# A change to a kernel

A Trainium2 kernel in raw Bass. Each change is traced through the code before it is run; then its result is given, and at the end why.

## The inputs

From the reference program:

~~~python
kernel_name = 'mk_macaron_d4_jaxref_r8_a52e1c'
~~~

The reference program's inputs, by name, type and shape:

~~~text
L0_attn_x: float32 [8, 256, 128]
L0_attn_w_qkv: float32 [128, 384]
L0_attn_w_out: float32 [128, 128]
L0_ffn_wqkv: float32 [2, 128, 1536]
L0_ffn_q_scale: float32 [2, 64]
L0_ffn_k_scale: float32 [2, 64]
L0_ffn_wo: float32 [2, 512, 128]
L0_ffn_ln_g: float32 [2, 128]
L0_ffn_ln_b: float32 [2, 128]
L0_ffn_w1: float32 [2, 128, 682]
L0_ffn_b1: float32 [2, 682]
L0_ffn_w2: float32 [2, 341, 128]
L0_ffn_b2: float32 [2, 128]
L1_attn_w_qkv: float32 [128, 384]
L1_attn_b_qkv: float32 [384]
L1_attn_w_out: float32 [128, 128]
L1_attn_b_out: float32 [128]
L1_ffn_W_fc: float32 [512, 128]
L1_ffn_W_proj: float32 [128, 512]
L2_attn_random_phases: float32 [128]
L2_attn_W_mag: float32 [128, 128]
L2_attn_b_mag: float32 [128]
L2_attn_W_q: float32 [128, 128]
L2_attn_b_q: float32 [128]
L2_attn_ln_g: float32 [512]
L2_attn_ln_b: float32 [512]
L2_attn_W1: float32 [256, 512]
L2_attn_b1: float32 [256]
L2_attn_W2: float32 [128, 256]
L2_attn_b2: float32 [128]
L2_ffn_W: float32 [128, 128]
L2_ffn_b: float32 [128]
L2_ffn_V_r: float32 [128, 32]
L2_ffn_C: float32 [128, 32]
L3_attn_gamma: float32 [128]
L3_attn_w_qkva: float32 [384, 128]
L3_ffn_ln1_g: float32 [128]
L3_ffn_ln1_b: float32 [128]
L3_ffn_ln2_g: float32 [128]
L3_ffn_ln2_b: float32 [128]
L3_ffn_mha_wq: float32 [2, 128, 16, 8]
L3_ffn_mha_bq: float32 [2, 16, 8]
L3_ffn_mha_wk: float32 [2, 128, 16, 8]
L3_ffn_mha_bk: float32 [2, 16, 8]
L3_ffn_mha_wv: float32 [2, 128, 16, 8]
L3_ffn_mha_bv: float32 [2, 16, 8]
L3_ffn_mha_wo: float32 [2, 16, 8, 128]
L3_ffn_mha_bo: float32 [2, 128]
L3_ffn_mha_rw: float32 [128, 2]
L3_ffn_mha_rb: float32 [2]
L3_ffn_ffn_rw: float32 [128, 8]
L3_ffn_ffn_rb: float32 [8]
L3_ffn_fw1: float32 [8, 128, 256]
L3_ffn_fw2: float32 [8, 256, 128]
~~~

## The kernel

This version passes the check below. Parts that the changes do not touch are left out, as marked.

~~~python
from contextlib import ExitStack
import numpy as np
import concourse.bass as bass
from concourse import mybir
F32 = mybir.dt.float32
BF16 = mybir.dt.bfloat16
U32 = mybir.dt.uint32
ALU = mybir.AluOpType
ACT = mybir.ActivationFunctionType
AXX = mybir.AxisListType.X
P = 128
BATCH, SEQ = 8, 256
TOKENS = BATCH * SEQ
CHUNK = 512
NCHUNK = TOKENS // CHUNK
PER = CHUNK // SEQ
BANK = 512
BANKS = 8
MASKED = -3.0e38
DEPTH, L0_HEADS, L0_DIM, WINDOW = 2, 8, 64, 64
INNER = L0_HEADS * L0_DIM
# ... lines 22 to 24 left out
HEADS, KD = 16, P // 16
# ... lines 26 to 28 left out
    at, out = 0, {}
    for name, columns in parts:
# ... lines 31 to 39 left out
COL = {n: i for i, n in enumerate(COLUMNS)}
# ... lines 41 to 50 stand in the diff
W, W_N = {}, {}
for _l in range(DEPTH):
    W[f"L0f{_l}"], W_N[f"L0f{_l}"] = packed([("qkv", 3 * INNER), ("wo", INNER),
# ... lines 54 to 64 left out
        self.sem, self.base = sem, base
# ... lines 66 to 69 left out
        self.eng, self.sem, self.n = eng, sem, 0
    def did(self, inst):
        inst.then_inc(self.sem, 1)
        self.n += 1
    def wait_ge(self):
        self.eng.wait_ge(self.sem, self.n)
class Arena:
    def __init__(self, whole, columns):
        self.whole, self.columns, self.used = whole, columns, 0
    def take(self, columns, rows=P):
        at = self.used
# ... lines 81 to 83 left out
    def take_bf16(self, columns, rows=P):
# ... lines 85 to 91 left out
class Kern:
    def __init__(self, nc, ctx, ins, out):
        self.nc, self.ctx, self.ins, self.out = nc, ctx, ins, out
        self.X = self.sbuf("residual", [P, TOKENS])
# ... lines 96 to 102 stand in the diff
        self.masks_b = self.sbuf("masks_b", [P, MASKS_N], BF16)
        self.minus = self.sbuf("minus", [PARTS * HEADS, SEQ], BF16)
        self.probs = self.sbuf("probs", [P, 16 * BATCH])
        self.arena_n = 28032 + 10 * P + P
        self.whole = self.sbuf("arena", [P, self.arena_n])
        self.ps = ctx.enter_context(nc.psum_tensor("ps", [P, BANKS, BANK], F32))
# ... lines 109 to 120 stand in the diff
        return self.ctx.enter_context(self.nc.sbuf_tensor(name, shape, dtype))
# ... lines 122 to 128 left out
        self.runs[what] = self.runs.get(what, -1) + 1
# ... lines 130 to 132 left out
    def K(self, name):
        at, n = CONST[name]
        return self.const[:, at:at + n]
    def C(self, name):
        return self.cols[:, COL[name]:COL[name] + 1]
    def wp(self, group, name):
        at, n = W[group][name]
        return self.wt[group][:, at:at + n]
    def mm(self, o, lhsT, rhs, start=True, stop=True):
        return self.nc.tensor.matmul(o, lhsT, rhs, start=start, stop=stop, skip_group_check=True)
# ... lines 143 to 147 left out
    def sig(self, name, per):
        return self.k.flag(name, per)
    def wait_ge(self, eng, flag, n):
        if n > 0:
            eng.wait_ge(flag.sem, flag.at(n))
# ... lines 153 to 164 left out
class Norm(Stage):
# ... lines 166 to 169 left out
        self.src, self.dst, self.eps, self.sq, self.sd, self.scale, self.shift = src, dst, eps, sq, sd, scale, shift
# ... lines 171 to 173 left out
    def sig(self, name, per):
        return self.k.flag(f"{self.tag}_{name}", per)
    def wait_done(self, eng, c):
        self.wait_ge(eng, self.done, c + 1)
    def center(self, c):
        self.k.mm(self.k.ps[:, self.centers[c], :], self.k.K("center"), self.src[:, chunk(c)]).then_inc(self.centered.sem, 1)
    def mean(self, eng, c):
        self.wait_ge(eng, self.squared, c + 1)
        self.k.mm(self.k.ps[:, self.means[c], :], self.k.K("mean"), self.sq[:, chunk(c)]).then_inc(self.summed.sem, 1)
# ... lines 183 to 186 left out
        k, S, sd = self.k, self.k.nc.scalar, self.sd[:, chunk(c)]
# ... lines 188 to 190 left out
        S.activation(sd, sd, ACT.Exp, scale=-0.5).then_inc(self.inverted.sem, 1)
    def finish(self, eng, ch, c):
        k, x, V, d = self.k, self.k.ps[:, self.centers[c], :], self.k.nc.vector, self.dst[:, chunk(c)]
# ... lines 194 to 201 left out
    def tensor(self, eng, src_ready=None):
# ... lines 203 to 216 left out
    def vector(self, eng, ch, each=None):
# ... lines 218 to 229 left out
class L0Norm(Stage):
# ... lines 231 to 249 left out
    def vector(self, eng, ch):
# ... lines 251 to 255 left out
        self.attend.shift_high(eng, 0)
# ... lines 257 to 263 stand in the diff
        a = self.arena
# ... lines 265 to 271 left out
        self.sums, self.norms2, self.trial, self.wide = self.sq[5], small[:, 0], small[:, 1], self.sq[6:8]
        self.va = [a.take(3 * INNER).rearrange("p (x c) -> p x c", x=3) for _ in range(3)]
        self.prob = [a.take(4 * SEQ).rearrange("p (j t s) -> p j t s", j=4, t=2) for _ in range(2)]
        self.probT = [a.take(2 * SEQ).rearrange("p (j t s) -> p j t s", j=2, t=2) for _ in range(4)]
        self.oT = [a.take(4 * SEQ).rearrange("p (j s) -> p j s", j=4) for _ in range(2)]
        self.spare = self.prob[1].rearrange("p j t s -> p (j t s)").rearrange("p (t s) -> p t s", t=2)
        self.rn = [a.take(64).rearrange("p (x m) -> p x m", x=4) for _ in range(2)]
        self.mx, self.negm, self.total, self.rinv = ([a.take(8) for _ in range(2)] for _ in range(4))
        C, N, G = NCHUNK, self.BLOCKS * NCHUNK, self.GROUPS
        self.low_shifted, self.high_shifted = self.sig("low_shifted", C), self.sig("high_shifted", C)
        self.projected, self.squared, self.rotated, self.placed = (self.sig(n, N) for n in ("projected", "squared", "rotated", "placed"))
        self.norm_summed, self.norm_copied, self.columned = (self.sig(n, C) for n in ("norm_summed", "norm_copied", "columned"))
        self.rooted, self.rn_ready, self.mixed = (self.sig(n, k_) for n, k_ in (("rooted", C), ("rn_ready", C), ("mixed", 32 * BATCH)))
        self.clamped, self.logged = self.sig("clamped", C), self.sig("logged", C)
        self.widened, self.spread, self.normed = self.sig("widened", BATCH), self.sig("spread", BATCH), self.sig("normed", G)
        self.valued, self.v_copied = self.sig("valued", self.TILES * C), self.sig("v_copied", self.TILES * C)
        self.scored, self.topped, self.weighed, self.o_copied = (self.sig(n, G) for n in ("scored", "topped", "weighed", "o_copied"))
        self.exped, self.inverted, self.scaled, self.turned, self.turn_copied = (
# ... lines 290 to 310 stand in the diff
        return self.prod[(n + 1) % 3], 2 * ((n - 3) // 2 + 1)
    def read(self, eng, n):
        self.wait_ge(eng, self.squared, min(n, self.BLOCKS * NCHUNK))
        self.wait_ge(eng, self.rotated, min(n, self.BLOCKS * NCHUNK))
# ... lines 315 to 318 left out
    def project(self, eng, G, second):
# ... lines 320 to 325 left out
        if n < self.BLOCKS:
# ... lines 327 to 339 stand in the diff
        k = self.k
        self.wait_ge(eng, self.squared, self.BLOCKS * (c + 1))
        self.wait_ge(eng, self.normed, 4 * c)
        for half in range(2):
            for m in range(4):
# ... lines 345 to 384 stand in the diff
        b, g = G // 2, G % 2
        self.wait_ge(eng, self.turn_copied, 2 * G + 2)
        self.wait_ge(eng, self.mixed, 32 * (b + 1))
        va = self.va[b % 3]
        for p in range(2):
            pt = self.probT[(2 * G + p) % 4]
            for x, (t, s0, n) in enumerate(((0, 0, P), (1, 0, WINDOW), (1, WINDOW, WINDOW))):
                for j in range(2):
                    h, at = 4 * g + 2 * p + j, p * SEQ + t * P + s0
                    o = mm(k.ps[L0_DIM * j:L0_DIM * (j + 1), 6, at:at + n], va[:, x, h * L0_DIM:(h + 1) * L0_DIM], pt[:, j, t, s0:s0 + n])
# ... lines 395 to 403 stand in the diff
        if self.r < DEPTH:
            eng.wait_ge(k.loaded[self.w], 16)
        for G in self.steps():
# ... lines 407 to 423 stand in the diff
                self.value(eng, self.value_at(G))
# ... lines 425 to 427 left out
                    o = k.nc.tensor.transpose(ps[:, 7, x * P:(x + 1) * P], self.sums[:, x * P:(x + 1) * P], k.K("ident"))
# ... lines 429 to 439 left out
            if G == self.GROUPS:
# ... lines 441 to 448 stand in the diff
                self.glu.norm.mean(eng, 2)
    def center(self, eng, c):
        self.wait_ge(eng, self.exped, 2 * self.GROUPS)
        self.read(eng, self.BLOCKS * NCHUNK)
        self.wait_ge(eng, self.v_copied, self.TILES * NCHUNK)
        self.glu.wait_shifted(eng, c)
        self.glu.norm.center(c)
    def shift_next(self, eng, c):
        self.wait_ge(eng, self.valued, self.TILES * NCHUNK)
        self.wait_ge(eng, self.rotated, self.BLOCKS * NCHUNK)
        self.wait_ge(eng, self.added, PER * (c + 1))
    def spread_norms(self, eng, c, b):
        k = self.k
        self.wait_ge(eng, self.widened, PER * c + b + 1)
        self.wait_ge(eng, self.clamped, c + 1)
        self.wait_ge(eng, self.normed, 2 * (PER * c + b))
        for g in range(2):
            for t in range(2):
                at, wide = g * SEQ + t * P, (2 * t + g) * P
                o = k.nc.tensor.transpose(k.ps[:, 7, at:at + P], self.wide[b][:, wide:wide + P], k.K("ident"))
        o.then_inc(self.spread.sem, 1)
    def exps(self, eng, G, p):
        k, S = self.k, self.k.nc.scalar
# ... lines 472 to 475 left out
        self.wait_ge(eng, self.turned, 2 * (G - 2) + p + 1)
# ... lines 477 to 483 stand in the diff
        n = 2 * self.pair_at(G) + second
        c, i = n // self.BLOCKS, n % self.BLOCKS
        self.wait_ge(eng, self.rotated, n + 1)
        self.wait_ge(eng, self.norm_summed, c)
        if i >= 4:
            self.wait_ge(eng, self.spread, PER * c)
        self.k.nc.scalar.activation(self.sq[i], self.k.ps[:, self.block_bank(n), :], ACT.Square).then_inc(self.squared.sem, 1)
    def shift_low(self, eng, c):
        self.wait_ge(eng, self.valued, self.TILES * (c - 1))
        shift_scalar(self.k.nc.scalar, self.k.X0[:, chunk(c)], self.H[c % 2], slice(0, CHUNK)).then_inc(self.low_shifted.sem, 1)
    def scalar(self, eng, ch):
        k, ps, S = self.k, self.k.ps, self.k.nc.scalar
        S.preload_act_table_set("natural_log_exp_and_others")
        for G in self.steps():
# ... lines 498 to 503 left out
            if c is not None:
                rn = self.rn[c % 2]
                self.wait_ge(eng, self.clamped, c + 1)
                S.activation(rn, self.norms2, ACT.Ln, bias=k.C("zero")).then_inc(self.logged.sem, 1)
                self.wait_ge(eng, self.logged, c + 1)
                S.activation(rn, rn, ACT.Exp, scale=-0.5).then_inc(self.rooted.sem, 1)
# ... lines 510 to 518 left out
            if self.live(G - 1):
# ... lines 520 to 522 left out
                S.activation(self.oT[b % 2][:, 2 * g:2 * g + 2, :], ps[:, 6, :].rearrange("p (j s) -> p j s", j=2), ACT.Copy).then_inc(self.o_copied.sem, 1)
# ... lines 524 to 537 left out
    def rotate(self, eng, G, second):
# ... lines 539 to 541 left out
        prod, placed = self.prod_at(n)
        self.wait_ge(eng, self.placed, placed)
        x = self.k.ps[:, self.block_bank(n), :].rearrange("p (b s) -> p b s", b=PER).unsqueeze(1).to_broadcast([P, 2, PER, SEQ])
        tab = self.tabs[2 * (i // 4) + i % 2].unsqueeze(2).to_broadcast([P, 2, PER, SEQ])
        self.k.nc.vector.tensor_tensor(prod.rearrange("p t (b s) -> p t b s", b=PER), x, tab, ALU.mult).then_inc(self.rotated.sem, 1)
    def value_copy(self, eng, v):
        b = v // 2
        self.wait_ge(eng, self.valued, v + 1)
        self.wait_ge(eng, self.weighed, 2 * (b - 2))
        self.k.nc.vector.tensor_copy(self.va[b % 3][:, 2 * (v % 2), :], self.k.ps[:, self.value_bank(v), :]).then_inc(self.v_copied.sem, 1)
    def make_table(self, x):
        k, V, half = self.k, self.k.nc.vector, x % 2
        name = "qk"[x // 2]
        tab, col = self.tabs[x], k.C(f"L0_{name}s{self.l}_{half}")
        V.tensor_scalar(tab[:, 0, :], k.K(f"cos_{name}"), col, None, ALU.mult)
        V.tensor_scalar(tab[:, 1, :], k.K(f"sin_{name}"), col, -1.0 if half else 1.0, ALU.mult, ALU.mult)
# ... lines 558 to 564 stand in the diff
        self.k.nc.vector.reciprocal(self.rinv[G % 2][:, at:at + 4], self.total[G % 2][:, at:at + 4]).then_inc(self.inverted.sem, 1)
    def shift_high(self, eng, c):
        self.wait_ge(eng, self.valued, self.TILES * (c - 1))
        dv, sv = seqs(self.H[c % 2][64:P, :]), seqs(self.k.X0[64:P, chunk(c)])
        V = self.k.nc.vector
        V.memset(dv[:, :, 0:1], 0.0)
        V.tensor_copy(dv[:, :, 1:SEQ], sv[:, :, 0:SEQ - 1]).then_inc(self.high_shifted.sem, 1)
    def vector(self, eng, ch):
# ... lines 573 to 586 stand in the diff
            b = self.batch_at(G)
# ... lines 588 to 594 stand in the diff
                V.tensor_scalar(self.norms2.rearrange("p x (m d) -> p x m d", m=4), rows, 1e-24, None, ALU.max).then_inc(self.clamped.sem, 1)
            if self.live(G - 1):
                self.turn_copy(eng, 2 * G - 2)
            if self.value_at(G) is not None:
                self.value_copy(eng, self.value_at(G))
            if self.live(G - 1):
                self.turn_copy(eng, 2 * G - 1)
# ... lines 602 to 621 stand in the diff
# ... lines 622 to 628 left out
    def refine(self, eng, ch, c):
        V, rn, s, t = self.k.nc.vector, self.rn[c % 2], self.norms2, self.trial
        self.wait_ge(eng, self.rooted, c + 1)
        ch.did(V.scalar_tensor_tensor(t, s, -0.5, rn, ALU.mult, ALU.mult))
        ch.wait_ge()
        ch.did(V.tensor_tensor(t, t, rn, ALU.mult))
        ch.wait_ge()
        V.scalar_tensor_tensor(rn, t, 1.5, rn, ALU.add, ALU.mult).then_inc(self.rn_ready.sem, 1)
    def norm_keys(self, eng, c, b):
        for g in range(2):
            kb = self.y[c % 2][:, 4 + 2 * g:6 + 2 * g, b * SEQ:(b + 1) * SEQ]
            self.wait_ge(eng, self.spread, PER * c + b + 1)
            self.wait_ge(eng, self.placed, self.BLOCKS * (c + 1))
            sp = self.k.ps[:, 7, g * SEQ:(g + 1) * SEQ].unsqueeze(1).to_broadcast([P, 2, SEQ])
            self.k.nc.vector.tensor_tensor(kb, kb, sp, ALU.mult).then_inc(self.normed.sem, 1)
    def place(self, eng, z):
        G, c, i = self.k.nc.gpsimd, z // 4, 2 * (z % 4)
# ... lines 646 to 652 stand in the diff
        G, p = q // 2, q % 2
        pr = self.prob[G % 2][:, 2 * p:2 * p + 2].rearrange("p j t s -> p (j t) s")
# ... lines 655 to 663 left out
    def sync(self, eng):
        for b in range(BATCH):
            va = self.va[b % 3]
            self.wait_ge(eng, self.v_copied, 2 * b + 2)
# ... lines 668 to 672 left out
        for G in self.steps():
# ... lines 674 to 683 left out
class L0Glu(Stage):
# ... lines 685 to 695 left out
        self.down, self.added = self.sig("down", NCHUNK), self.sig("added", NCHUNK)
    def shift_low(self, c):
        shift_scalar(self.k.nc.scalar, self.k.X0, self.H2, chunk(c)).then_inc(self.low_shifted.sem, 1)
    def shift_high(self, c):
        shift_vector(self.k.nc.vector, self.k.X0, self.H2, chunk(c)).then_inc(self.high_shifted.sem, 1)
# ... lines 701 to 704 left out
        k, ps, mm = self.k, self.k.ps, self.k.mm
# ... lines 706 to 727 left out
    def scalar(self, eng, ch):
        k, ps, S = self.k, self.k.ps, self.k.nc.scalar
        self.shift_low(3)
        for c in range(NCHUNK):
            for j, (at, n) in enumerate(HID_BLOCKS):
# ... lines 733 to 744 left out
                S.activation(self.g[u % 2][0:n, :], ps[0:n, 2 * (u % 2) + 1, :], ACT.Gelu,
                             bias=k.C(f"L0_b1{self.l}_{3 + j}")[0:n, :]).then_inc(self.gelued.sem, 1)
    def vector(self, eng, ch):
        k, ps, V = self.k, self.k.ps, self.k.nc.vector
# ... lines 749 to 776 left out
class L0Scan(Stage):
# ... lines 778 to 785 left out
        self.keys, self.values, self.queries = (self.sig(n, NCHUNK) for n in ("keys", "values", "queries"))
        self.copied = self.sig("copied", 2 * NCHUNK)
        self.keyed, self.added = self.sig("keyed", 2 * NCHUNK), self.sig("added", NCHUNK)
        self.weighed, self.out, self.done = self.sig("weighed", 2 * NCHUNK), self.sig("out", NCHUNK), self.sig("done", NCHUNK)
    def tensor(self, eng, ch):
        k, ps, mm = self.k, self.k.ps, self.k.mm
# ... lines 792 to 824 left out
        k, ps, S = self.k, self.k.ps, self.k.nc.scalar
# ... lines 826 to 833 left out
    def vector(self, eng, ch):
        k, ps, V = self.k, self.k.ps, self.k.nc.vector
# ... lines 836 to 839 left out
        for n in range(NCHUNK + 1):
# ... lines 841 to 856 left out
            if c >= 0:
                X = k.X[:, chunk(c)]
# ... lines 859 to 861 left out
        G = self.k.nc.gpsimd
# ... lines 863 to 876 left out
        self.down, self.copied, self.added = (self.sig(n, NCHUNK) for n in ("down", "copied", "added"))
        self.spiked, self.counted = (self.sig(n, SPIKE_STEPS * NCHUNK) for n in ("spiked", "counted"))
    def tensor(self, eng, ch):
        k, ps, mm = self.k, self.k.ps, self.k.mm
# ... lines 881 to 913 left out
        for x, at in enumerate(((1, 4), (2, 4), (3, 2))):
# ... lines 915 to 919 left out
        for x, at in enumerate(((2, 1), (3, 1), (3, 3))):
# ... lines 921 to 932 left out
        k, ps, S = self.k, self.k.ps, self.k.nc.scalar
# ... lines 934 to 954 left out
        k, V = self.k, self.k.nc.vector
# ... lines 956 to 987 left out
class SmallHeads(Stage):
    PAIRS, QUADS, LAG = HEADS // 2, HEADS // 4, 25
    STACKS, ROWS = STACKS, KD * len(SLOTS)
    NORM_CENTERS, NORM_SQUARES, NORM_MEANS, NORM_INVERTS, NORM_FINISHES = (4, 6, 12), (25, 29, 30), (29, 38, 41), (31, 42, 44), (40, 44, 45)
    next = None
    def __init__(self, k, name, group, tag, members, causal):
        super().__init__(k, name)
        a = self.arena
        self.group, self.tag, self.members, self.units, self.causal = group, tag, members, BATCH * members, causal
        self.h = a.take(TOKENS)
        self.whole = [a.take(TOKENS) for _ in range(self.STACKS)]
# ... lines 999 to 1006 left out
        self.mx = [a.take(2 * HEADS).rearrange("p (t h) -> p t h", t=2) for _ in range(2)]
# ... lines 1008 to 1017 left out
        U, H = self.units, HEADS
        self.cleared, self.opened = self.sig("cleared", 1), self.sig("opened", 1)
        self.projected, self.biased, self.low = (self.sig(n, U) for n in ("projected", "biased", "low"))
        self.valued, self.v_copied = self.sig("valued", U), self.sig("v_copied", U)
        self.scored, self.topped = self.sig("scored", H * U), self.sig("topped", H * U)
        self.mx_split, self.mx_turned, self.mx_copied = (self.sig(n, U) for n in ("mx_split", "mx_turned", "mx_copied"))
        self.shifted, self.exped, self.selected = self.sig("shifted", H * U), self.sig("exped", H * U), self.sig("selected", self.PAIRS * U)
# ... lines 1025 to 1027 left out
        self.summed, self.added = self.sig("summed", BATCH), self.sig("added", BATCH)
# ... lines 1029 to 1045 left out
        return steps.index(t) if self.next is not None and t in steps else None
# ... lines 1047 to 1060 left out
    def project(self, eng, u):
        k, ms, bs = self.k, self.member(u), self.tokens(u)
# ... lines 1063 to 1067 left out
    def bias(self, eng, u):
# ... lines 1069 to 1074 left out
    def heads_tensor(self, eng):
        k_, ps, mm, T, U = self.k, self.k.ps, self.k.mm, self.k.nc.tensor, self.units
        for s, k, i in self.steps():
# ... lines 1078 to 1123 left out
            if self.is_unit(k):
                e, q, kk = i % 2, self.q[k % self.STACKS], self.kk[k % self.STACKS]
                rows = slice(64 * e, 64 * e + self.ROWS)
# ... lines 1127 to 1130 left out
                for t in range(2):
                    keys = SEQ if t else self.n1
# ... lines 1133 to 1135 left out
            if g is not None:
# ... lines 1137 to 1142 left out
                for t, (st, cnt, at) in enumerate(((0, SEQ, 0), (SEQ - self.n1, self.n1, SEQ))):
                    for e in range(2):
                        rows = slice(64 * e, 64 * e + self.ROWS + PARTS)
# ... lines 1146 to 1176 left out
        k_, ps, S = self.k, self.k.ps, self.k.nc.scalar
# ... lines 1178 to 1222 left out
    def heads_vector(self, eng, ch):
        ps, V = self.k.ps, self.k.nc.vector
        for s, k, i in self.steps():
            if self.is_unit(k):
# ... lines 1227 to 1230 left out
                mx = self.mx[k % 2][:, :, at:at + 1]
# ... lines 1232 to 1238 left out
            if i == 5 and self.is_unit(u):
                self.wait_ge(eng, self.turned, u + 1)
                rows = ps[:, 7, :].rearrange("p (a d) -> p a d", d=32)[:, :, 0:2 * (KD + 1)].rearrange("p a (j d) -> p a j d", j=2)
# ... lines 1242 to 1256 left out
    def heads_gpsimd(self, eng, ch):
        G, U = self.k.nc.gpsimd, self.units
        for s, k, i in self.steps():
# ... lines 1260 to 1265 left out
            if i == 0 and self.is_unit(u):
                mx, parts = self.mx[u % 2], self.mx_parts[u % 2]
                self.wait_ge(eng, self.topped, HEADS * (u + 1))
                self.wait_ge(eng, self.mx_turned, u - 1)
                mx = mx.rearrange("p t (e g) -> p (t e) g", e=2)
# ... lines 1271 to 1294 left out
    def sync(self, eng):
        U = self.units
        for k in range(-2, U + 1):
# ... lines 1298 to 1305 left out
            if self.is_unit(u):
# ... lines 1307 to 1319 left out
                rows = scratch.rearrange("a (r e g) s -> e (a r) (g s)", g=self.PAIRS, e=2)
# ... lines 1321 to 1337 left out
        G = self.k.nc.gpsimd
# ... lines 1339 to 1346 left out
class L1Attend(SmallHeads):
# ... lines 1348 to 1403 left out
    def out_vector(self, b):
        X = self.k.X[:, b * SEQ:(b + 1) * SEQ]
# ... lines 1406 to 1417 left out
        k, ps, mm = self.k, self.k.ps, self.k.mm
# ... lines 1419 to 1434 left out
        k, ps, S = self.k, self.k.ps, self.k.nc.scalar
# ... lines 1436 to 1449 left out
        k, V = self.k, self.k.nc.vector
# ... lines 1451 to 1491 left out
        k, ps, mm = self.k, self.k.ps, self.k.mm
# ... lines 1493 to 1538 left out
        S = self.k.nc.scalar
# ... lines 1540 to 1543 left out
        S.activation(cos_out, cos_out, ACT.Sin, bias=self.quarter, scale=-1.0).then_inc(self.sined.sem, 1)
    def scalar(self, eng, ch):
        k, ps, S = self.k, self.k.ps, self.k.nc.scalar
# ... lines 1547 to 1582 left out
        V = self.k.nc.vector
# ... lines 1584 to 1595 left out
        k, V = self.k, self.k.nc.vector
# ... lines 1597 to 1603 left out
        V, mag = self.k.nc.vector, self.mag[:, chunk(n)]
# ... lines 1605 to 1610 left out
        V, x = self.k.nc.vector, self.k.X[:, chunk(c)]
# ... lines 1612 to 1614 left out
        k, ps, V = self.k, self.k.ps, self.k.nc.vector
# ... lines 1616 to 1618 left out
        ch.did(V.tensor_scalar(self.phi, k.K("pos"), k.C("ph"), None, ALU.mult))
# ... lines 1620 to 1679 left out
        G = self.k.nc.gpsimd
# ... lines 1681 to 1709 left out
        k, ps, mm = self.k, self.k.ps, self.k.mm
# ... lines 1711 to 1722 left out
        k, ps, S = self.k, self.k.ps, self.k.nc.scalar
# ... lines 1724 to 1737 left out
        k, ps, V = self.k, self.k.ps, self.k.nc.vector
# ... lines 1739 to 1763 left out
class Router:
    def __init__(self, stage, n, lo, e, probs, rep, mean, small):
        self.s, self.n, self.lo, self.e, self.probs, self.rep, self.mean, self.small = stage, n, lo, e, probs, rep, mean, small
        self.meaned, self.summed, self.shifted, self.exped = (stage.sig(x, 1) for x in ("route_meaned", "route_summed", "route_shifted", "route_exped"))
# ... lines 1768 to 1780 left out
    def vector(self, eng, ch):
        s, k, V, e, mx = self.s, self.s.k, self.s.k.nc.vector, self.e, self.small
# ... lines 1783 to 1804 left out
class L3Attend(SmallHeads):
# ... lines 1806 to 1809 left out
        self.first = Norm(k, k.X, k.X0, "eps5", *work, means=(1, 3, 5, 3), tag="first_norm")
# ... lines 1811 to 1875 left out
        k, V = self.k, self.k.nc.vector
# ... lines 1877 to 1914 left out
    def out_vector(self, b):
        X0 = self.k.X0[:, b * SEQ:(b + 1) * SEQ]
        self.k.nc.vector.scalar_tensor_tensor(X0, self.k.ps[:, 7, 0:SEQ], self.bop[:, b:b + 1], X0, ALU.add, ALU.add).then_inc(self.added.sem, 1)
AHEAD = 3
class L3Experts(Stage):
# ... lines 1920 to 1975 left out
    def vector(self, eng, ch):
# ... lines 1977 to 2022 left out
        for n in range(N + 2):
# ... lines 2024 to 2030 left out
            if u >= 0 and u % TOP_K == TOP_K - 1:
                b = u // TOP_K
                bs = slice(b * SEQ, (b + 1) * SEQ)
                self.wait_ge(eng, self.down, u + 1)
                TT(k.X0[:, bs], k.X0[:, bs], ps[:, 4 + b % 2, 0:SEQ], ALU.add).then_inc(self.added.sem, 1)
                self.wait_ge(eng, self.added, b + 1)
                V.scalar_tensor_tensor(k.X[:, bs], k.X0[:, bs], 0.5, k.X[:, bs], ALU.mult, ALU.add).then_inc(self.merged.sem, 1)
# ... lines 2038 to 2041 left out
    def sync(self, eng):
        for e in range(EXPERTS):
            eng.dma_start(self.experts[:, e * EXPERT_N:(e + 1) * EXPERT_N], self.k.ins["experts"][e * P:(e + 1) * P]).then_inc(self.arrived.sem, 16)
        if self.is_last:
            for c in range(NCHUNK):
                self.wait_ge(eng, self.merged, PER * (c + 1))
# ... lines 2048 to 2058 left out
def program(nc, ins, out, stages=tuple(range(12))):
    with ExitStack() as ctx:
# ... lines 2061 to 2070 left out
        with nc.Block() as block:
            @block.sync
# ... lines 2073 to 2081 stand in the diff
                eng.wait_ge(k.minus_set, 1)
# ... lines 2083 to 2092 left out
                for sem in k.loaded.values():
                    eng.wait_ge(sem, 16)
# ... lines 2095 to 2103 stand in the diff
                    eng.drain().then_inc(k.stage_over, 1)
            @block.scalar
            def _(eng):
                ch = Chain(eng, k.scalar_step)
                for n in ("x", "const", "cols"):
                    eng.wait_ge(k.loaded[n], 16)
                for n, s in enumerate(plan):
                    begin(eng, n)
                    s.scalar(eng, ch)
# ... lines 2113 to 2124 stand in the diff
                    eng.drain().then_inc(k.stage_over, 1)
            @block.gpsimd
# ... lines 2127 to 2133 stand in the diff
                    eng.drain().then_inc(k.stage_over, 1)
def constants():
    c = {}
    eye = np.eye(P)
    c["ident"], c["mean"] = eye, np.full((P, P), 1.0 / P)
    c["center"] = eye - 1.0 / P
# ... lines 2140 to 2152 stand in the diff
    t = np.arange(SEQ, dtype=f4)
# ... lines 2154 to 2158 left out
    four = lambda a: np.concatenate([a.T] * 4, 0)
    c["cos_q"], c["sin_q"] = four(8.0 * np.cos(fr) * sc), four(8.0 * np.sin(fr) * sc)
# ... lines 2161 to 2167 stand in the diff
    d = {x: np.zeros((P, P)) for x in ("dft_k1", "dft_k2", "dft_v1", "dft_v2", "idft1", "idft2")}
    for h in range(8):
        r = slice(16 * h, 16 * h + 16)
# ... lines 2171 to 2187 left out
def layout(a):
# ... lines 2189 to 2193 left out
    for l in range(DEPTH):
# ... lines 2195 to 2205 left out
        wo = a["L0_ffn_wo"][l].reshape(4, P, P).transpose(1, 0, 2).reshape(P, INNER)
# ... lines 2207 to 2227 left out
    low = np.concatenate([a["L2_ffn_V_r"].T, a["L2_ffn_C"].T], 1)
# ... lines 2229 to 2238 left out
    g["L3m"] = [np.concatenate([by_feature(m) for m in perm(a["L3_ffn_mha_wq"])], 1),
# ... lines 2240 to 2242 left out
                np.broadcast_to(a["L3_ffn_mha_rb"], (P, M_EXPERTS)), np.broadcast_to(a["L3_ffn_ffn_rb"], (P, EXPERTS))]
    experts = np.concatenate([a["L3_ffn_fw1"], a["L3_ffn_fw2"].reshape(EXPERTS, 2, P, P).transpose(0, 2, 1, 3).reshape(EXPERTS, P, FF)], 2)
# ... lines 2245 to 2259 stand in the diff
    for n, parts in g.items():
        out[n] = np.concatenate(parts, 1)
    return {n: np.ascontiguousarray(v, dtype=f) for n, v in out.items()}
def kernel(**inputs):
# ... lines 2264 to 2267 left out
    ins = {n: nc.dram_tensor(f"in_{n}", v.shape, F32, kind="ExternalInput").ap() for n, v in arrays.items()}
# ... lines 2269 to 2272 left out
~~~

## The check

Each version is built for the chip and then run in the instruction-level simulator with its race detector on. The run must end, and the outputs must be finite and agree with the reference within bounds. A version can fail by a data race, a semaphore race, a deadlock, NaN or inf, wrong values, a read of memory that it has not written, or a refusal by the build. The simulator fills memory that was never written with NaN and refuses most reads of bytes that still belong to an earlier tile.

## Change 1, to the kernel above

~~~diff
--- before.py
+++ after.py
@@ -41,10 +41,11 @@
 ROUTE = M_EXPERTS + EXPERTS
 CONST, CONST_N = packed([("ident", P), ("center", P), ("mean", P),
                          ("cos_q", SEQ), ("sin_q", SEQ), ("cos_k", SEQ), ("sin_k", SEQ),
-                         ("pos", SEQ), ("headsum", 32), ("meanrow", 16), ("dft_k1", P), ("dft_k2", P), ("dft_v1", P), ("dft_v2", P),
+                         ("pos", SEQ), ("headsum", 32), ("dft_k1", P), ("dft_k2", P), ("dft_v1", P), ("dft_v2", P),
                          ("idft1", P), ("idft2", P), ("earlier", EXPERTS * EXPERTS), ("expert_row", EXPERTS)])
-MASKS_N = 6 * P + SEQ
-TILEROW_N = 4 * P
+LOCAL, LOCAL_N = 3 * P, 7 * 64
+SHIFTED = LOCAL + 2 * LOCAL_N
+MASKS_N = SHIFTED + 96
 PARTS, STACKS = 3, 4
 SLOTS = ((0, 2), (1, 1), (2, 0), (0, 1), (1, 0), (0, 0))
 RUNS = ((0, 3 * KD, PARTS * KD), (3, 2 * KD, (PARTS + 1) * KD), (5, KD + PARTS, (PARTS + 2) * KD))
@@ -96,7 +97,6 @@
         self.X0 = self.sbuf("stream", [P, TOKENS])
         self.const = self.sbuf("const", [P, CONST_N])
         self.cols = self.sbuf("cols", [P, len(COLUMNS)])
-        self.tilerow = self.sbuf("tilerow", [4, TILEROW_N])
         self.low = self.sbuf("low_rank", [RANK, 2 * P])
         self.wt = {n: self.sbuf(f"w_{n}", [P, k]) for n, k in W_N.items()}
         self.ident_b = self.sbuf("ident_b", [P, P], BF16)
@@ -109,12 +109,14 @@
         self.scratch = nc.dram_tensor("scratch", (STACKS, 2 * (PARTS + 2), P, SEQ), BF16, kind="Internal").ap()
         self.sems, self.raised, self.runs = {}, {}, {}
         self.stage_over = self.sem("stage_over")
-        self.loaded = {n: self.sem(f"loaded_{n}") for n in ("x", "const", "masks", "cols", "tilerow", "low", *W_N)}
+        self.loaded = {n: self.sem(f"loaded_{n}") for n in ("x", "const", "masks", "cols", "low", *W_N)}
         self.ready = self.sem("tables_ready")
         self.stored, self.minus_set, self.minus_stored = (self.sem(n) for n in ("stored", "minus_set", "minus_stored"))
         self.vector_step, self.scalar_step, self.pool_step = (self.sem(n) for n in ("vector_step", "scalar_step", "pool_step"))
-        self.mask_q, self.mask_k = self.masks_b[:, 0:3 * P], self.masks_b[:, 3 * P:6 * P]
-        self.local = self.masks_b[:, 6 * P:6 * P + SEQ]
+        self.masks_f = self.whole[:, 4 * TOKENS:4 * TOKENS + MASKS_N]
+        self.mask_q = self.masks_b[:, 0:LOCAL]
+        self.local = [self.masks_b[:, LOCAL + x * LOCAL_N:LOCAL + (x + 1) * LOCAL_N] for x in range(2)]
+        self.shifted = [self.masks_b[:, SHIFTED + 32 - 32 * x:SHIFTED + 96 - 32 * x] for x in range(2)]
     def sem(self, name):
         return self.ctx.enter_context(self.nc.semaphore(name))
     def sbuf(self, name, shape, dtype=F32):
@@ -257,7 +259,7 @@
         for c in range(1, NCHUNK):
             n.finish(eng, ch, c)
 class L0Attend(Stage):
-    GROUPS, BLOCKS, TILES = 2 * BATCH, 8, 4
+    GROUPS, BLOCKS, TILES, OUT_AWAY = 2 * BATCH, 8, 4, 5
     glu = None
     def __init__(self, k, l):
         super().__init__(k, "l0_attend")
@@ -290,21 +292,21 @@
             self.sig(n, 2 * G) for n in ("exped", "inverted", "scaled", "turned", "turn_copied"))
         self.summed, self.added = self.sig("summed", BATCH), self.sig("added", BATCH)
     def steps(self):
-        return range(-5, self.GROUPS + 3)
+        return range(-6, self.GROUPS + 3)
     def pair_at(self, G):
-        return G + 5 if G + 5 < 4 * NCHUNK else None
+        return G + 6 if G + 6 < 4 * NCHUNK else None
     def value_at(self, G):
-        return G + 3 if 2 <= G + 3 < 2 * BATCH else None
+        return G + 3 if 1 <= G + 3 < 2 * BATCH else None
     def normed_at(self, G):
-        return (G + 1) // 4 if G % 4 == 3 and 0 <= G + 1 < self.GROUPS else None
-    def keyed_at(self, G):
-        return self.normed_at(G - 1)
+        return (G + 2) // 4 if G % 4 == 2 and 0 <= G + 2 < self.GROUPS else None
+    def keyed_at(self, G, b):
+        return self.normed_at(G - 1 - b)
     def shifted_at(self, G):
-        return (G + 2) // 4 + 1 if G % 4 == 2 and (G + 2) // 4 + 1 < NCHUNK else None
+        return (G + 7) // 4 if G % 4 == 1 and (G + 7) // 4 < NCHUNK else None
     def block_bank(self, n):
         return n % 4 if n < self.BLOCKS else 4 + (n // 2 + 1 + n % 2) % 2
     def value_bank(self, v):
-        return 4 + v % 2
+        return 4 + (v + 1) % 2
     def prod_at(self, n):
         if n < self.BLOCKS:
             return (self.prod + [self.spare])[n % 4], 2 * ((n - 4) // 2 + 1)
@@ -327,13 +329,13 @@
             self.read(eng, n - 3)
         else:
             self.read(eng, n - (2 if second else 0))
-            self.wait_ge(eng, self.v_copied, z - 1 if second else z - 2)
+            self.wait_ge(eng, self.v_copied, z - 2 if second else z - 3)
         k.mm(k.ps[:, self.block_bank(n), :], k.wp(self.w, "qkv")[:, i * P:(i + 1) * P], self.H[c % 2]).then_inc(self.projected.sem, 1)
     def value(self, eng, v):
         k = self.k
         c, at = v // self.TILES, v % self.TILES * P
-        if v > 2:
-            self.read(eng, 2 * (v + 1) + 1)
+        if v > 1:
+            self.read(eng, 2 * v + 5)
         self.wait_ge(eng, self.v_copied, v - 1)
         k.mm(k.ps[:, self.value_bank(v), :], self.H[c % 2][:, at:at + P], k.wp(self.w, "qkv")[:, 2 * INNER:3 * INNER]).then_inc(self.valued.sem, 1)
     def norm_sums(self, eng, c):
@@ -345,40 +347,67 @@
                 o = k.mm(k.ps[32 * m:32 * m + 32, 7, :], k.K("headsum"), self.sq[2 * m + half], start=half == 0, stop=half == 1)
         o.then_inc(self.norm_summed.sem, 1)
     def score(self, eng, G):
-        k, ps, mm = self.k, self.k.ps, self.k.mm
+        k, mm = self.k, self.k.mm
         b, g, at = G // 2, G % 2, G // 2 % PER * SEQ
         y = self.y[b // PER % 2]
-        self.wait_ge(eng, self.placed, self.BLOCKS * (b // PER) + 4)
-        self.wait_ge(eng, self.normed, G + 1)
-        self.wait_ge(eng, self.exped, 2 * G)
-        for j in range(4):
-            mm(ps[:, j, 0:SEQ], k.ident_b[:], k.local, stop=False)
-        for half in range(2):
-            for j in range(4):
-                rows = slice(32 * j, 32 * j + 32)
-                mm(ps[:, j, 0:P], y[rows, 2 * g + half, at:at + P], y[rows, 4 + 2 * g + half, at:at + P], start=False, stop=half == 1)
-        for half in range(2):
-            for w in range(2):
-                q0 = at + P + w * WINDOW
-                for j in range(4):
-                    rows = slice(32 * j, 32 * j + 32)
-                    o = mm(ps[w * WINDOW:(w + 1) * WINDOW, j, P:SEQ], y[rows, 2 * g + half, q0:q0 + WINDOW], self.keys(y[rows, 4 + 2 * g + half, at:at + SEQ], w),
-                           start=False, stop=half == 1)
+        if G < 2:
+            self.wait_ge(eng, self.normed, G + 1)
+        if self.r == 0 and G == 0:
+            eng.wait_ge(k.ready, 1)
+        self.wait_ge(eng, self.exped, 2 * (G - 1 if self.late(G) and self.late(G - 1) else G))
+        for js in ((0, 1), (2, 3)) if self.late(G) else ((0, 1, 2, 3),):
+            for x in range(2):
+                for w in range(2):
+                    for j in js:
+                        rows = slice(32 * j, 32 * j + 32)
+                        mm(self.scores(G, j)[w * WINDOW:(w + 1) * WINDOW], k.shifted[x][rows], k.local[x][rows, 3 * WINDOW * w:3 * WINDOW * w + SEQ], start=x == 0, stop=False)
+            self.wait_ge(eng, self.placed, self.BLOCKS * (b // PER) + 4)
+            self.wait_ge(eng, self.normed, G + 1)
+            for t in range(2):
+                for half in range(2):
+                    for w in range(2):
+                        q0 = at + t * P + w * WINDOW
+                        for j in js:
+                            rows = slice(32 * j, 32 * j + 32)
+                            kb = y[rows, 4 + 2 * g + half, at:at + SEQ]
+                            o = mm(self.scores(G, j)[w * WINDOW:(w + 1) * WINDOW, t * P:(t + 1) * P], y[rows, 2 * g + half, q0:q0 + WINDOW],
+                                   self.keys(kb, w) if t else kb[:, 0:P], start=False, stop=half == 1)
         o.then_inc(self.scored.sem, 1)
+    def late(self, G):
+        return G >= self.GROUPS - 6
+    def scores(self, G, j):
+        if self.late(G):
+            return self.k.ps[:, 2 * (G % 2) + j % 2, j // 2 * SEQ:(j // 2 + 1) * SEQ]
+        return self.k.ps[:, j, 0:SEQ]
+    def all_scores(self, G):
+        ps = self.k.ps
+        if self.late(G):
+            return ps[:, 2 * (G % 2):2 * (G % 2) + 2, :].rearrange("p x (y t s) -> p y x t s", y=2, t=2)
+        return ps[:, 0:4, 0:SEQ].rearrange("p (y x) (t s) -> p y x t s", y=2, t=2)
     def keys(self, y, w):
         parts = y.rearrange("p (x s) -> p x s", s=WINDOW)
         return parts[:, 2:4] if w else parts[:, 2:0:-1]
+    def turn_bank(self, q):
+        G = q // 2 + 1
+        return 4 + (G + 1) % 2 if q % 2 and G >= self.GROUPS - 6 else 6
+    def out_bank(self, b):
+        return 7 if b >= self.OUT_AWAY else 6
     def turn(self, eng, q):
         k, G, p = self.k, q // 2, q % 2
         self.wait_ge(eng, self.scaled, q + 1)
-        if p:
+        bank = self.turn_bank(q)
+        if bank != 6:
+            self.read(eng, self.BLOCKS * NCHUNK)
+            self.wait_ge(eng, self.v_copied, min(G + 4, self.TILES * NCHUNK))
+            self.wait_ge(eng, self.turn_copied, q - 1)
+        elif p:
             self.wait_ge(eng, self.turn_copied, q)
         else:
             self.wait_ge(eng, self.o_copied, G)
-        self.wait_ge(eng, self.added, (G - 1) // 2)
+            self.wait_ge(eng, self.added, min((G - 1) // 2, self.OUT_AWAY))
         for j in range(2):
             for t in range(2):
-                o = k.nc.tensor.transpose(k.ps[:, 6, (2 * j + t) * P:(2 * j + t + 1) * P], self.prob[G % 2][:, 2 * p + j, t, :], k.K("ident"))
+                o = k.nc.tensor.transpose(k.ps[:, bank, (2 * j + t) * P:(2 * j + t + 1) * P], self.prob[G % 2][:, 2 * p + j, t, :], k.K("ident"))
         o.then_inc(self.turned.sem, 1)
     def weigh(self, eng, G):
         k, mm = self.k, self.k.mm
@@ -395,9 +424,13 @@
         o.then_inc(self.weighed.sem, 1)
     def sum_heads(self, eng, b):
         k = self.k
-        self.wait_ge(eng, self.o_copied, min(2 * b + 3, self.GROUPS))
+        self.wait_ge(eng, self.o_copied, 2 * b + 2 if b >= self.OUT_AWAY else 2 * b + 3)
+        if b == self.OUT_AWAY:
+            self.wait_ge(eng, self.normed, self.GROUPS)
+        elif b > self.OUT_AWAY:
+            self.wait_ge(eng, self.added, b)
         for j in range(4):
-            o = k.mm(k.ps[:, 6, 0:SEQ], k.wp(self.w, "wo")[:, j * P:(j + 1) * P], self.oT[b % 2][:, j, :], start=j == 0, stop=j == 3)
+            o = k.mm(k.ps[:, self.out_bank(b), 0:SEQ], k.wp(self.w, "wo")[:, j * P:(j + 1) * P], self.oT[b % 2][:, j, :], start=j == 0, stop=j == 3)
         o.then_inc(self.summed.sem, 1)
     def tensor(self, eng, ch):
         k, ps = self.k, self.k.ps
@@ -407,17 +440,17 @@
             c = self.normed_at(G)
             if self.live(G):
                 self.score(eng, G)
-            if self.keyed_at(G) is not None:
-                self.spread_norms(eng, self.keyed_at(G), 1)
+            for x in range(2):
+                if self.keyed_at(G, x) is not None:
+                    self.spread_norms(eng, self.keyed_at(G, x), x)
             if G == self.GROUPS:
                 self.center(eng, 1)
             if self.batch_at(G) is not None:
                 self.sum_heads(eng, self.batch_at(G))
             if G == self.GROUPS:
                 self.glu.norm.mean(eng, 0)
-            if G == -1:
-                for v in range(2):
-                    self.value(eng, v)
+            if G == -2:
+                self.value(eng, 0)
             if c is not None:
                 self.norm_sums(eng, c)
             if self.value_at(G) is not None:
@@ -441,8 +474,6 @@
                 self.glu.norm.mean(eng, 1)
             if self.live(G - 1):
                 self.weigh(eng, G - 1)
-            if c is not None:
-                self.spread_norms(eng, c, 0)
             if G == self.GROUPS - 1:
                 self.center(eng, 0)
             if G == self.GROUPS:
@@ -477,7 +508,7 @@
         for j in (2 * p, 2 * p + 1):
             for t in range(2):
                 at = 2 * j + t
-                o = S.activation(self.prob[G % 2][:, j, t, :], k.ps[:, j, t * P:(t + 1) * P], ACT.Exp, bias=self.negm[G % 2][:, at:at + 1],
+                o = S.activation(self.prob[G % 2][:, j, t, :], self.scores(G, j)[:, t * P:(t + 1) * P], ACT.Exp, bias=self.negm[G % 2][:, at:at + 1],
                                  scale=rn[:, 2 * (b % PER) + t, 4 * g + j:4 * g + j + 1], accum_out=self.total[G % 2][:, at:at + 1])
         o.then_inc(self.exped.sem, 1)
     def square(self, eng, G, second):
@@ -558,7 +589,7 @@
     def turn_copy(self, eng, q):
         self.wait_ge(eng, self.turned, q + 1)
         self.wait_ge(eng, self.weighed, (q - 4) // 2 + 1)
-        self.k.nc.vector.tensor_copy(self.probT[q % 4].rearrange("p j t s -> p (j t s)"), self.k.ps[:, 6, :]).then_inc(self.turn_copied.sem, 1)
+        self.k.nc.vector.tensor_copy(self.probT[q % 4].rearrange("p j t s -> p (j t s)"), self.k.ps[:, self.turn_bank(q), :]).then_inc(self.turn_copied.sem, 1)
     def invert(self, eng, ch, q):
         G, at = q // 2, q % 2 * 4
         self.wait_ge(eng, self.exped, q + 1)
@@ -573,14 +604,13 @@
         k, ps, V, l = self.k, self.k.ps, self.k.nc.vector, self.l
         for G in self.steps():
             c = self.normed_at(G)
-            if G == -1:
-                for v in range(2):
-                    self.value_copy(eng, v)
+            if G == -2:
+                self.value_copy(eng, 0)
             if self.live(G):
                 b, g = G // 2, G % 2
                 rq = self.rn[b // PER % 2][:, 2 * (b % PER):2 * (b % PER) + 2, 4 * g:4 * g + 4].rearrange("p t j -> p j t")
                 self.wait_ge(eng, self.scored, G + 1)
-                ch.did(V.tensor_reduce(self.mx[G % 2], ps[:, 0:4, 0:SEQ].rearrange("p j (t s) -> p j t s", t=2), AXX, ALU.max))
+                ch.did(V.tensor_reduce(self.mx[G % 2].rearrange("p (y x t) -> p y x t", y=2, x=2), self.all_scores(G), AXX, ALU.max))
                 ch.wait_ge()
                 V.scalar_tensor_tensor(self.negm[G % 2].rearrange("p (j t) -> p j t", t=2), self.mx[G % 2].rearrange("p (j t) -> p j t", t=2), -1.0, rq,
                                        ALU.mult, ALU.mult).then_inc(self.topped.sem, 1)
@@ -588,7 +618,7 @@
             if b is not None:
                 bs = slice(b * SEQ, (b + 1) * SEQ)
                 self.wait_ge(eng, self.summed, b + 1)
-                V.tensor_tensor(k.X0[:, bs], k.X0[:, bs], ps[:, 6, 0:SEQ], ALU.add).then_inc(self.added.sem, 1)
+                V.tensor_tensor(k.X0[:, bs], k.X0[:, bs], ps[:, self.out_bank(b), 0:SEQ], ALU.add).then_inc(self.added.sem, 1)
             if c is not None:
                 rows = ps[:, 7, :].rearrange("p (x m d) -> p x m d", x=4, m=4)[:, :, :, 0:4]
                 self.wait_ge(eng, self.columned, c + 1)
@@ -602,20 +632,19 @@
             if G == self.GROUPS:
                 for x in range(2):
                     self.glu.norm.finish(eng, ch, x)
-            if self.keyed_at(G) is not None:
-                self.norm_keys(eng, self.keyed_at(G), 1)
+            for x in range(2):
+                if self.keyed_at(G, x) is not None:
+                    self.norm_keys(eng, self.keyed_at(G, x), x)
             if self.live(G):
                 self.invert(eng, ch, 2 * G)
-            if c is not None:
-                self.refine(eng, ch, c)
             if self.pair_at(G) is not None:
                 self.rotate(eng, G, 0)
             if self.live(G):
                 self.invert(eng, ch, 2 * G + 1)
+            if c is not None:
+                self.refine(eng, ch, c)
             if self.pair_at(G) is not None:
                 self.rotate(eng, G, 1)
-            if c is not None:
-                self.norm_keys(eng, c, 0)
             if self.shifted_at(G) is not None:
                 self.shift_high(eng, self.shifted_at(G))
             if G == self.GROUPS - 2:
@@ -646,7 +675,7 @@
         first, second = self.prod_at(2 * z)[0], self.prod_at(2 * z + 1)[0]
         y = self.y[c % 2]
         self.wait_ge(eng, self.rotated, 2 * z + 2)
-        self.wait_ge(eng, self.scored, 4 * (c - 1))
+        self.wait_ge(eng, self.scored, 4 * (c - 1) - (z % 2 == 0))
         G.tensor_tensor(y[:, i, :], first[:, 0, :], second[:, 1, :], ALU.add).then_inc(self.placed.sem, 1)
         G.tensor_tensor(y[:, i + 1, :], second[:, 0, :], first[:, 1, :], ALU.add).then_inc(self.placed.sem, 1)
     def scale(self, eng, q):
@@ -2073,9 +2102,8 @@
             def _(eng):
                 eng.dma_start(k.X[:], ins["x"]).then_inc(k.loaded["x"], 16)
                 eng.dma_start(k.const[:], ins["const"]).then_inc(k.loaded["const"], 16)
-                eng.dma_start(k.whole[:, 0:MASKS_N], ins["masks"]).then_inc(k.loaded["masks"], 16)
+                eng.dma_start(k.masks_f[:], ins["masks"]).then_inc(k.loaded["masks"], 16)
                 eng.dma_start(k.cols[:], ins["cols"]).then_inc(k.loaded["cols"], 16)
-                eng.dma_start(k.tilerow[:], ins["tilerow"]).then_inc(k.loaded["tilerow"], 16)
                 eng.dma_start(k.low[:], ins["low"]).then_inc(k.loaded["low"], 16)
                 for n in ("L0f0", "L0f1", "L0a", "L1f", "L1a", "L2", "L3a", "L3m"):
                     eng.dma_start(k.wt[n][:], ins[n]).then_inc(k.loaded[n], 16)
@@ -2095,9 +2123,8 @@
             @block.tensor
             def _(eng):
                 ch = None
-                for n in ("x", "const", "tilerow"):
+                for n in ("x", "const"):
                     eng.wait_ge(k.loaded[n], 16)
-                eng.wait_ge(k.ready, 1)
                 for n, s in enumerate(plan):
                     begin(eng, n)
                     s.tensor(eng, ch)
@@ -2113,12 +2140,9 @@
                     eng.drain().then_inc(k.stage_over, 1)
             @block.vector
             def _(eng):
-                V = nc.vector
                 ch = Chain(eng, k.vector_step)
-                for n in ("x", "const", "cols", "masks"):
+                for n in ("x", "const", "cols"):
                     eng.wait_ge(k.loaded[n], 16)
-                V.tensor_copy(k.ident_b[:], k.K("ident"))
-                V.tensor_copy(k.masks_b[:], k.whole[:, 0:MASKS_N]).then_inc(k.ready, 1)
                 for n, s in enumerate(plan):
                     begin(eng, n)
                     s.vector(eng, ch)
@@ -2127,7 +2151,10 @@
             def _(eng):
                 ch = Chain(eng, k.pool_step)
                 nc.gpsimd.memset(k.minus[:], -1.0).then_inc(k.minus_set, 1)
-                eng.wait_ge(k.loaded["const"], 16)
+                for n in ("const", "masks"):
+                    eng.wait_ge(k.loaded[n], 16)
+                nc.gpsimd.tensor_copy(k.ident_b[:], k.K("ident"))
+                nc.gpsimd.tensor_copy(k.masks_b[:], k.masks_f[:]).then_inc(k.ready, 1)
                 for n, s in enumerate(plan):
                     begin(eng, n)
                     s.gpsimd(eng, ch)
@@ -2140,13 +2167,13 @@
     i, j = np.arange(P)[:, None], np.arange(P)[None, :]
     causal = np.where(j > i, MASKED, 0.0)
     c["mask_q"] = np.concatenate([causal, np.zeros((P, P)), causal], 1)
-    c["mask_k"] = np.concatenate([causal.T, np.zeros((P, P)), causal.T], 1)
-    key = np.arange(P)[None, :]
-    first = np.where((i < key) | (i > key + WINDOW), MASKED, 0.0)
-    inside = i % WINDOW
-    later = np.where((key > inside + WINDOW) | (key < inside), MASKED, 0.0)
-    later = np.where(i < WINDOW, np.roll(later, WINDOW, 1), later)
-    c["masks"] = np.concatenate([c.pop("mask_q"), c.pop("mask_k"), first, later], 1)
+    inside, key = (np.arange(P) % 32)[:, None], np.arange(WINDOW)[None, :]
+    tables = []
+    for x in range(2):
+        own, before = np.where(key > inside + 32 * x, MASKED, 0.0), np.where(key < inside + 32 * x, MASKED, 0.0)
+        tables += [own, np.full((P, WINDOW), MASKED), own, before, own, before, own]
+    shift = np.concatenate([np.zeros((P, 32)), np.tile(np.eye(32), (4, 1)), np.zeros((P, 32))], 1)
+    c["masks"] = np.concatenate([c.pop("mask_q"), *tables, shift], 1)
     f4 = np.float32
     half = np.arange(0, L0_DIM, 2, dtype=f4)
     inv_freq = (f4(1.0) / f4(10000.0) ** (half / f4(L0_DIM))).astype(f4)
@@ -2161,7 +2188,6 @@
     c["cos_k"], c["sin_k"] = four(np.cos(fr) / sc), four(np.sin(fr) / sc)
     c["pos"] = np.broadcast_to(t, (P, SEQ))
     c["headsum"] = np.where(i // 32 == np.arange(32)[None, :], 1.0, 0.0)
-    c["meanrow"] = np.broadcast_to(np.eye(4).reshape(1, 16) / P, (P, 16))
     n = np.arange(16)
     re = np.array([np.cos(2 * np.pi * f * n / 16) for f in range(9)])
     im = np.array([-np.sin(2 * np.pi * f * n / 16) for f in range(9)])
@@ -2245,15 +2271,11 @@
     col["eps5"], col["eps6"], col["eps8"], col["zero"] = (np.full(P, e) for e in (1e-5, 1e-6, 1e-8, 0.0))
     c = constants()
     col["partition"] = np.arange(P)
-    tilerow = np.zeros((4, 4, P))
-    for t in range(4):
-        tilerow[t, t] = 1.0
     out = {
         "x": a["L0_attn_x"].reshape(TOKENS, P).T,
         "const": np.concatenate([c[n] for n in CONST], 1),
         "masks": c["masks"],
         "cols": np.stack([col[n] for n in COLUMNS], 1),
-        "tilerow": tilerow.reshape(4, TILEROW_N),
         "low": low,
         "experts": experts.reshape(EXPERTS * P, EXPERT_N),
     }
~~~

### Trace

1. The hunks in order.
- Constants: `meanrow` and `tilerow` go. MASKS_N = 384 + 2·448 + 96 = 1376.
- Kern: `masks_f` is arena columns 8192..9567; `mask_k` goes; `local` and `shifted` become lists.
- Steps start at -6. The schedule functions and `value_bank` change.
- `project` and `value`: waits on `v_copied`, `squared`, `rotated`.
- `score`: mask matmuls, banks 0-3, a late layout.
- `turn`/`turn_copy`: banks 4/5 late. `sum_heads`: bank 7 from b=5.
- Tensor and vector loops: spread, key norming, refine and value 0 move.
- `place`: one fewer `scored` for even z.
- Prologue: the Pool engine makes `ident_b` and `masks_b`, then raises `ready`.
- Host tables follow.

2. Do the mask tables agree with the keys? The shift block is zeros32, eye32, zeros32. `shifted[0]` takes columns 32..95, so outputs 0-31 receive `local[0]`; `shifted[1]` takes 0..63, so outputs 32-63 receive `local[1]`. Each table is own, masked, own, before, own, before, own. For w=0 the slice 0..255 gives own, masked for queries 0-63, then own, before; `parts[:, 2:0:-1]` supplies keys 128-191, then 64-127. For w=1 the slice 192..447 gives before, own, before, own, which fits keys 0-127 and parts 2:4. At i=40, x=1 gives inside=8, limit 40. The values are right.

3. Accumulation flags. x=0 starts, x=1 and the products add. w=0 writes quadrants 0-1 and w=1 quadrants 2-3, so neither start clears the other (the Trainium skill's PSUM page: a start clears bits over bank × written quadrants). Late, heads 0 and 2 share a bank. Would head 2's start drop head 0's partial sum? The `for js` loop is outermost, so head 0 is finished before head 2 starts. Its data stays, only bits go. The two heads do use different row tiles in one bank back to back. The same PSUM page names overlap of such writes as a collision hazard, and no wait separates head 0's last w=1 write from head 2's w=1 mask write. This stays a residual risk on the chip; whether the simulator models overlap inside one in-order engine is not printed.

4. Bank reuse for scores. G=9 fills banks 0-3. G=10 waits `exped` 20, all of G=9. G=11 also waits 20 and takes banks 2,3; G=12 waits 22, so G=10 is read out of banks 0,1. G=15 waits 28, so G=13 has left banks 2,3. For G=0 the early masks overwrite projection banks; `normed` 1 implies `placed` 8 and thus `rotated`, and norm sums imply `squared`. Closed.

5. Operands. Late `all_scores` has free strides 256, 512, 128, 1: four free dimensions, against a 4-D operand layout. The output is viewed y x t, matching j=2y+x. The Trainium skill does not give the reduce's own limit, but the 4-D layout covers it.

6. Projection and value banks, start. Value 0 uses bank 5, value 1 bank 4. At G=-2, n=8 uses bank 5 and n=9 bank 4. Taking left-out z as n//2=4, the waits are `v_copied` 1 and 2, exactly those two. At G=-1, value 2 in bank 5 reads to 9, covering n=8; n=10 in bank 4 waits 2; n=11 in bank 5 waits 3. Generally value v waits 2v+5, covering n=2v+4 in its bank; v-2 is covered by `v_copied` v-1. v=15 is capped at 32. Vector copies 0 at the head of step -2 and 1 later in it, so value 1 has a consumer.

7. H rotation. Shift 1 at G=-3 precedes pair 4 at -2. Shift 2 at G=1 waits `valued` 4, value 3 at step 0. Shift 3 at G=5 waits 8, value 7 at step 4. No cycle.

8. Norm chain for c. Squares end at step 4c-3, norm sums at 4c-2, spread and key norming b=0 at 4c-1, b=1 at 4c after score 4c. Score 4c needs `normed` 4c+1, from step 4c-1; score 4c+2 needs 4c+3, from step 4c. Spread b=1 needs 4c+2, already made. Squares of blocks 4+ of the next chunk start at step 4c and wait `spread` 2c+2, issued earlier that step on TensorE. Last c=3: steps 10, 11, 12. No circle appears. The calls that raise `widened` are left out.

9. `place`. z=4c needs `scored` 4c-5, groups to 4c-6. The outstanding group 4c-5 has g=1 and reads blocks 2,3,6,7; even z writes 0,1 or 4,5. Odd z keeps the full wait. Pool at step 4c-6 needs a score of that same step. Closed.

10. Turn banks. q=19 at step 10 uses bank 5 and waits reads 32 and `v_copied` 14. Does value 14 at step 11, bank 5, overwrite it? `weigh(9)` in step 10 waits `turn_copied` 20 on the same queue first. q=21 uses bank 4, value 13 copied (wait 15); value 15 in bank 4 follows `weigh(10)`. q=23 uses bank 5 with wait 16. q=31 uses bank 5 at step 16. The glu norm's bank list is left out, so overlap there cannot be decided.

11. Out banks. Sum 4 in bank 6 waits `o_copied` 11; the turn of G=11 waits `added` 5. Later even turns need only 5, since sums moved. Sum 5 in bank 7 waits `normed` 16, after every spread has been read; sums 6 and 7 wait `added` 6 and 7. Bank 7 is otherwise only in the norm chain among the printed lines of `L0Attend`.

12. Prologue. `masks_f` is written by DMA and read by Pool after `loaded["masks"]`. TensorE waits `ready` before the first `masks_b` read; `ident_b` is no longer read in `score`. Pool's copies precede its stage drain. Whether the first stage reaches column 8192 is in left-out lines, as is any remaining user of `mask_k` or `tilerow`.

13. Weighing: every printed moved access has a covering wait. The riskiest is the late score bank sharing, closed for accumulation by the outer `js` loop and for reuse by `exped`; next is bank 5 under value 14, closed by `weigh`. The forecast is a pass, with residual doubt on unseen glu banks and row-tile overlap.

Verdict before the run: it passes the check (chance of passing: 77 in 100).

### Result

The version failed with a data race.

~~~text
PsumBankConflict: PSUM bank conflict (core 0): PE WRITE(ps) and the earlier PE WRITE(ps) both use PSUM bank 0, partitions 0-31, and nothing orders them: the earlier instruction is PE instruction #806 and engine PE is only synchronized with PE instructions through #772. PSUM collision: two Tensor Engine matmuls from different row tiles (stationary operands at SBUF partitions 0 and 64, tiling mode 32x64) write the same PSUM bank quadrant (partitions 0-63 and 0-63) without ordering. The PE array runs different row tiles of one tiling mode concurrently; on trn2 this is NRT error 1004 (PSUM_COLLISION) at 4 or more fp32 columns per matmul and silently wrong sums at 1-2 columns.
Prior Instruction I-1860 :  PE Matmult out=[dt.float32@ps_set+128:[[4096, 64], [1, 128]]] in=[dt.float32@arena_set+6016:[[29440, 32], [-64, 2], [1, 64]], dt.float32@arena_set+3968:[[29440, 32], [1, 64]]] start_tensor_calc=False stop_tensor_calc=True tile_size=(32, 64) tile_position=(0, 0) 
Current Instruction I-1864 :  PE Matmult out=[dt.float32@ps_set+256:[[4096, 64], [1, 256]]] in=[dt.bfloat16@masks_b_set+88448:[[1376, 32], [1, 256]], dt.bfloat16@masks_b_set+89376:[[1376, 32], [1, 64]]] start_tensor_calc=True stop_tensor_calc=False tile_size=(32, 64) tile_position=(64, 0) 
~~~

## Trying a fix

Step 3 already found this fault. In bank 0, I-1860 is head 0's product on row tile 0; I-1864 is head 2's mask start on row tile 64. Ordering `js` does not keep the two from overlapping. TensorE must wait for the first pair's completion, once per late group.

~~~diff
--- before.py
+++ after.py
@@ -289,4 +289,5 @@
         self.valued, self.v_copied = self.sig("valued", self.TILES * C), self.sig("v_copied", self.TILES * C)
         self.scored, self.topped, self.weighed, self.o_copied = (self.sig(n, G) for n in ("scored", "topped", "weighed", "o_copied"))
+        self.half_scored = self.sig("half_scored", 6)
         self.exped, self.inverted, self.scaled, self.turned, self.turn_copied = (
             self.sig(n, 2 * G) for n in ("exped", "inverted", "scaled", "turned", "turn_copied"))
@@ -373,4 +374,7 @@
                             o = mm(self.scores(G, j)[w * WINDOW:(w + 1) * WINDOW, t * P:(t + 1) * P], y[rows, 2 * g + half, q0:q0 + WINDOW],
                                    self.keys(kb, w) if t else kb[:, 0:P], start=False, stop=half == 1)
+            if js == (0, 1):
+                o.then_inc(self.half_scored.sem, 1)
+                self.wait_ge(eng, self.half_scored, G - self.GROUPS + 7)
         o.then_inc(self.scored.sem, 1)
     def late(self, G):
~~~

Groups 10 to 15 raise `half_scored` to 1 through 6 and wait for that same count before heads 2 and 3 start. The increment sits on an already issued matmul, so the wait cannot deadlock. The new semaphore takes the place of the dropped `loaded_tilerow`, so the total should hold. `exped` orders bank reuse between groups. The main doubt is a hidden fault, most likely between the late turn banks and the unprinted glu norm banks. Chance of passing: 79 in 100.

The patched version passed the check.

The run confirms that with this order the late groups pass, the second of `DEPTH` included; the patched version was not run on a chip. It cures the fault, since a real completion now separates the row tiles. It gives up the overlap of the first pair's last matmuls with the second pair's mask products, and keeps the rest of the change. The feared clash of turn and glu norm banks did not show.

## Why change 1 failed

The rule is in the message and in the Trainium skill's PSUM page: different row tiles of one tiling mode may not write one bank quadrant at once, and software has to order them. Before the change `ps[:, j, ...]` gave each head a bank of its own.

By the skill's TensorE page matmuls complete in program order, so one increment on the pair's last matmul covers both banks. The failing writes are wider than the 4 columns from which error 1004 is raised, so a chip would be harmed too.

The trace in hindsight. Step 3 went wrong. It saw that "no wait separates head 0's last w=1 write from head 2's w=1 mask write", and then left it as a residual risk on the chip, open whether the simulator models overlap "inside one in-order engine". The first pair caught was a w=0 one.

Its "head 0 is finished before head 2 starts" took loop order for completion, which settles the accumulation flags but not the overlap. The PSUM page it cited puts the ordering of different row tiles on software. Step 13 then counted every moved access as covered, and forecast a pass.

Step 10 also miscounted. In `turn`, G is `q // 2`, so `min(G + 4, ...)` gives 13, 14 and 15 for q=19, 21 and 23, not 14, 15 and 16. Those counts still cover values 12, 13 and 14, the last ones in the banks used, so its finding stands.

To carry over. When a change makes matmuls of one tiling mode whose stationary operands start at different partition groups share a PSUM bank and quadrant, look for a wait or an explicit drain between them; issue order on TensorE does not separate row tiles.
